# A change to a kernel

A Trainium2 kernel in raw Bass. Each change is traced through the code before it is run; then its result is given, and at the end why.

## The inputs

The reference program's inputs, by name, type and shape:

~~~text
dense_ctx: float32 [2048, 16]
ids: int32 [2048, 27]
tbl_0: float32 [1250, 128]
tbl_1: float32 [1250, 128]
tbl_2: float32 [125000, 128]
tbl_3: float32 [1250, 128]
tbl_4: float32 [1000, 128]
tbl_5: float32 [1000, 128]
tbl_6: float32 [12500, 128]
tbl_7: float32 [1250, 128]
tbl_8: float32 [1000, 128]
tbl_9: float32 [12500, 128]
tbl_10: float32 [1000, 128]
tbl_11: float32 [1000, 128]
tbl_12: float32 [12500, 128]
tbl_13: float32 [1250, 128]
tbl_14: float32 [1250, 128]
tbl_15: float32 [1250, 128]
tbl_16: float32 [12500, 128]
tbl_17: float32 [1000, 128]
tbl_18: float32 [12500, 128]
tbl_19: float32 [12500, 128]
tbl_20: float32 [1000, 128]
tbl_21: float32 [12500, 128]
tbl_22: float32 [1250, 128]
tbl_23: float32 [1000, 128]
tbl_24: float32 [1000, 128]
tbl_25: float32 [1000, 128]
tbl_26: float32 [12500, 128]
W_top1: float32 [367, 512]
b_top1: float32 [512]
W_top2: float32 [512, 256]
b_top2: float32 [256]
W_top3: float32 [256, 1]
~~~

## The kernel

This version passes the check below.

~~~python
import concourse.bass as bass
from concourse import mybir
from contextlib import ExitStack
import numpy as np
P = 128
FEATURES = 27
DIM = 128
DENSE = 16
HALVES = 2
MACRO = HALVES * P
N_ONE_HOT = 9
def feature_order(table_rows):
    smallest = sorted(range(len(table_rows)), key=lambda f: (table_rows[f], f))[:N_ONE_HOT]
    one_hot = sorted(smallest)
    return [f for f in range(len(table_rows)) if f not in one_hot], one_hot
def pair_rows(order):
    rows = []
    for j in range(1, len(order)):
        for i in range(j):
            lo, hi = min(order[i], order[j]), max(order[i], order[j])
            rows.append(hi * (hi - 1) // 2 + lo)
    return rows
def build(nc, dense, ids, ids_t, tables, w1, b1, w2, b2, w3, out):
    f32, f32r, i32 = mybir.dt.float32, mybir.dt.float32r, mybir.dt.int32
    ALU, ACT = mybir.AluOpType, mybir.ActivationFunctionType
    batch = ids.shape[0]
    MACROS = batch // MACRO
    gathered, one_hot = feature_order([t.shape[0] for t in tables])
    NG, NO = len(gathered), len(one_hot)
    CHUNKS = 8
    ROWS_P = tables[one_hot[0]].shape[0] // CHUNKS
    HID1, HID2 = w2.shape
    NI = FEATURES - 1
    BLOCK = 32
    NJ = FEATURES - 1
    QUADS = P // 4
    BANK = 512
    BANKS = 2
    QB = QUADS // BANKS
    PAIRS = FEATURES * NJ // 2
    K1 = PAIRS + DENSE + 1
    KC = -(-K1 // P)
    K_LAST = K1 - (KC - 1) * P
    N1, N2 = HID1 // P, HID2 // P
    XP, OHR = 4, 8
    TB = -(-NG // 4)
    UPM = 2 * TB + NO
    GROUPS = ([(0, 1)] if NO % 2 else []) + [(k, 2) for k in range(NO % 2, NO, 2)]
    STEPS = [(k, n, c) for k, n in GROUPS for c in range(CHUNKS)]
    OPM = len(STEPS)
    AHEAD = GROUPS[1][0]
    MIDDLE = 2 * OHR
    HEAD = OHR
    EARLY = GROUPS[len(GROUPS) // 2][0]
    EARLY = GROUPS[len(GROUPS) // 2][0]
    ACT_PACKS = 18
    STAGES = 4
    EARLY_ROWS = 4 * (TB - 1)
    ID_PARTS = [(0, GROUPS[0][1]), (GROUPS[1][0], GROUPS[2][0]), (GROUPS[2][0], NO)]
    assert N2 == 2 and OPM % OHR == 0 and QB * NJ <= BANK and QUADS == BLOCK
    ctx = ExitStack()
    with ctx:
        def sb(name, shape, dt=f32):
            return ctx.enter_context(nc.sbuf_tensor(name, shape, dt))
        def sem(name):
            return ctx.enter_context(nc.semaphore(name))
        ident = sb("ident", [P, P])
        first_row = sb("first_row", [P, 1])
        table_hi = [sb(f"table_hi{k}", [P, CHUNKS, DIM], f32r) for k in range(NO)]
        table_lo = [sb(f"table_lo{k}", [P, CHUNKS, DIM], f32r) for k in range(NO)]
        index = [sb(f"index{h}", [P, FEATURES], i32) for h in range(HALVES)]
        rows = [sb(f"rows{h}", [P, NG * DIM]) for h in range(HALVES)]
        id_rows = sb("id_rows", [P, NO, MACRO], i32)
        id_steps = sb("id_steps", [P, NO, MACRO])
        hot = [sb(f"hot{s}", [P, 2, MACRO], f32r) for s in range(OHR)]
        waiting = sb("waiting", [P, NO, P])
        emb = [sb(f"emb{h}", [P, QUADS, 4, FEATURES]) for h in range(HALVES)]
        byj = sb("byj", [P, HALVES, NJ, BLOCK])
        free = [emb[1][:, :, :, :].rearrange("p q s f -> p (q s f)")[:, i * CHUNKS * DIM:(i + 1) * CHUNKS * DIM]
                for i in range(STAGES - 1)]
        free += [byj[:, :, :, :].rearrange("p h j i -> p (h j i)")[:, 0:CHUNKS * DIM]]
        stage = [f.rearrange("p (c d) -> p c d", c=CHUNKS) for f in free]
        feats = sb("feats", [P, HALVES, K1])
        feats_t = sb("feats_t", [P, KC, MACRO])
        w1_sb = sb("w1_sb", [P, KC, HID1])
        w2_sb = sb("w2_sb", [P, N1, HID2])
        b2_sb = sb("b2_sb", [P, N2])
        w3_sb = sb("w3_sb", [P, N2])
        h1 = sb("h1", [P, N1, MACRO])
        h2 = sb("h2", [P, N2, MACRO])
        ones = sb("ones", [P, 1])
        weighed_h2 = sb("weighed_h2", [P, MACRO])
        y_row = sb("y_row", [1, MACRO])
        look = [ctx.enter_context(nc.psum_tensor(f"look{i}", [P, BANK], f32)) for i in range(XP)]
        prod = ctx.enter_context(nc.psum_tensor("prod", [P, BANKS, BANK], f32))
        mlp = [ctx.enter_context(nc.psum_tensor(f"mlp{i}", [P, BANK], f32)) for i in range(2)]
        half_banks = [[mlp[1], mlp[0]], [look[0], look[1]]]
        zeroed = sem("zeroed")
        consts_made = sem("consts_made")
        pads_set = sem("pads_set")
        weights_in = sem("weights_in")
        stage_in = [sem(f"stage_in{s}") for s in range(STAGES)]
        hi_made = sem("hi_made")
        lo_made = sem("lo_made")
        index_in = [sem(f"index_in{h}") for h in range(HALVES)]
        gather_open = sem("gather_open")
        rows_in = [sem(f"rows_in{h}") for h in range(HALVES)]
        last_rows_in = [sem(f"last_rows_in{h}") for h in range(HALVES)]
        first_ids_in = [sem(f"first_ids_in{i}") for i in range(len(ID_PARTS) - 1)]
        ids_in = sem("ids_in")
        steps_made = sem("steps_made")
        hot_made = sem("hot_made")
        hot_used = sem("hot_used")
        turned_rows = sem("turned_rows")
        look_read = sem("look_read")
        joined = sem("joined")
        prod_full = sem("prod_full")
        blocks_turned = sem("blocks_turned")
        pairs_packed = sem("pairs_packed")
        last_packed = sem("last_packed")
        dense_in = sem("dense_in")
        turned_full = sem("turned_full")
        turned_read = sem("turned_read")
        l1_full, l1_read = sem("l1_full"), sem("l1_read")
        l2_full, l2_read = sem("l2_full"), sem("l2_read")
        h2_half_weighed = sem("h2_half_weighed")
        h2_weighed = sem("h2_weighed")
        l3_full, l3_read = sem("l3_full"), sem("l3_read")
        y_out = sem("y_out")
        N_WEIGHTS = KC + 4
        block = ctx.enter_context(nc.Block())
        def is_first(m):
            return isinstance(m, int) and m == 0
        def uses(m):
            return NO + m * UPM
        def rows_at(m, h):
            return 0 if h == 0 else TB if is_last(m) else TB + EARLY
        def table_at(k):
            return TB + k if k < EARLY else 2 * TB + k
        def use_before(m, v):
            if v >= XP:
                return uses(m) + (v - XP + 1)
            if is_first(m):
                return max(k for k in range(NO) if k % XP == v % XP) + 1
            return uses(m - 1) + (max(x for x in range(UPM) if x % XP == v % XP) + 1)
        def is_last(m):
            return isinstance(m, int) and m == MACROS - 1
        def over_macros(engine, body, last_body=None):
            body(0)
            body(1)
            with engine.Fori(2, MACROS - 1) as m:
                body(m)
            (last_body or body)(MACROS - 1)
        @block.sync
        def _(sp):
            def load_index(m, h):
                if not is_first(m):
                    sp.wait_ge(turned_rows, (m - 1) * (2 * TB) + (h + 1) * TB)
                sp.dma_start(index[h][:, :], ids[bass.ds(m * MACRO + h * P, P), :]).then_inc(index_in[h], 16)
            def load_first_ids(i):
                first, last = ID_PARTS[i]
                sp.dma_start(id_rows[0:ROWS_P, first:last, :],
                             ids_t[0:1, first:last, :].broadcast_to([ROWS_P, last - first, MACRO])).then_inc(
                                 first_ids_in[i] if i < len(ID_PARTS) - 1 else ids_in, 16)
            def load_ids(m):
                sp.wait_ge(steps_made, m + (len(ID_PARTS) - 1))
                sp.dma_start(id_rows[0:ROWS_P, :, :],
                             ids_t[bass.ds(m, 1), :, :].broadcast_to([ROWS_P, NO, MACRO])).then_inc(ids_in, 16)
            def load_stage(k):
                if k >= STAGES:
                    sp.wait_ge(lo_made, k - STAGES + 1)
                sp.dma_start(stage[k % STAGES][0:ROWS_P, :, :],
                             tables[one_hot[k]].rearrange("(p c) d -> p c d", c=CHUNKS)
                             ).then_inc(stage_in[k % STAGES], 16)
            def load_weights():
                for c in range(KC):
                    n = P if c < KC - 1 else K_LAST - 1
                    sp.dma_start(w1_sb[0:n, c, :], w1[c * P:c * P + n, :]).then_inc(weights_in, 16)
                sp.dma_start(w1_sb[K_LAST - 1:K_LAST, KC - 1, :], b1).then_inc(weights_in, 16)
                sp.dma_start(w2_sb[:, :, :], w2.rearrange("(c p) n -> p c n", p=P)).then_inc(weights_in, 16)
                sp.dma_start(b2_sb[:, :], b2).then_inc(weights_in, 16)
                sp.dma_start(w3_sb[:, :], w3).then_inc(weights_in, 16)
            def store_y(u, halves=0):
                sp.wait_ge(l3_read, u + halves)
                sp.dma_start(out[bass.ds((u - 1) * MACRO, MACRO), :].rearrange("b o -> o b"),
                             y_row[0:1, :]).then_inc(y_out, 16)
            def macro(m, ids=True):
                if ids:
                    load_ids(m + 2)
                load_index(m + 1, 0)
                if not isinstance(m, int) or m >= 2:
                    store_y(m - 1)
                load_index(m + 1, 1)
            load_index(0, 0)
            load_stage(0)
            load_first_ids(0)
            load_stage(1)
            load_stage(2)
            load_first_ids(1)
            load_index(0, 1)
            load_stage(3)
            load_first_ids(2)
            for k in range(4, NO):
                load_stage(k)
            load_ids(1)
            load_weights()
            macro(0)
            macro(1)
            with sp.Fori(2, MACROS - 2) as m:
                macro(m)
            macro(MACROS - 2, ids=False)
            store_y(MACROS - 2)
            store_y(MACROS - 1)
            store_y(MACROS, halves=1)
            sp.wait_ge(y_out, 16 * MACROS)
        @block.gpsimd
        def _(pool):
            nc.gpsimd.memset(ident[:, :], 0.0).then_inc(zeroed, 1)
            nc.gpsimd.iota(first_row[:, :], pattern=[[0, 1]], base=0, channel_multiplier=CHUNKS,
                           allow_small_or_imprecise_dtypes=True).then_inc(consts_made, 1)
            pool.wait_ge(zeroed, 1)
            nc.gpsimd.affine_select(out=ident[:, :], in_=ident[:, :], compare_op=ALU.not_equal, fill=1.0,
                                    base=0, pattern=[[-1, P]], channel_multiplier=1).then_inc(consts_made, 1)
            def gather_macro(m):
                for h in range(HALVES):
                    pool.wait_ge(index_in[h], m * 16 + 16)
                    if not is_first(m):
                        pool.wait_ge(turned_rows, (m - 1) * (2 * TB) + (h + 1) * TB)
                    pool.sem_inc(gather_open, 1)
                    for g, f in enumerate(gathered):
                        nc.gpsimd.indirect_dma_start(
                            out=rows[h][:, g * DIM:(g + 1) * DIM], out_offset=None, in_=tables[f],
                            in_offset=bass.IndirectOffsetOnAxis(ap=index[h][:, f:f + 1], axis=0),
                        ).then_inc(rows_in[h] if g < EARLY_ROWS else last_rows_in[h], 16)
            over_macros(pool, gather_macro)
        @block.tensor
        def _(pe):
            pe.wait_ge(consts_made, 2)
            pe.wait_ge(pads_set, 3)
            def open_look(m, v):
                pe.wait_ge(look_read, use_before(m, v))
                return look[v % XP]
            def turn_rows(m, h):
                pe.wait_ge(rows_in[h], (m + 1) * (16 * EARLY_ROWS))
                for t in range(TB):
                    if t == TB - 1:
                        pe.wait_ge(last_rows_in[h], (m + 1) * (16 * (NG - EARLY_ROWS)))
                    bank = open_look(m, rows_at(m, h) + t)
                    for g in range(min(4, NG - 4 * t)):
                        at = (4 * t + g) * DIM
                        last = nc.tensor.transpose(bank[:, g * P:(g + 1) * P], rows[h][:, at:at + DIM], ident[:, :])
                    last.then_inc(turned_rows, 1)
            def look_up(m, open_bank, first_table, last_table):
                for x, (k, n, c) in enumerate(STEPS):
                    if not first_table <= k < last_table:
                        continue
                    if c == 0:
                        bank = [open_bank(k + i) for i in range(n)]
                        if is_first(m):
                            pe.wait_ge(lo_made, k + n)
                    pe.wait_ge(hot_made, m * OPM + (x + 1))
                    for i in range(n):
                        seen = hot[x % OHR][0:ROWS_P, i, :]
                        nc.tensor.matmul(bank[i][:, 0:MACRO], table_hi[k + i][0:ROWS_P, c, :], seen,
                                         start=(c == 0), stop=False)
                        last = nc.tensor.matmul(bank[i][:, 0:MACRO], table_lo[k + i][0:ROWS_P, c, :], seen,
                                                start=False, stop=(c == CHUNKS - 1))
                    last.then_inc(hot_used, 1)
            def first_bank_of(k):
                if k >= XP:
                    pe.wait_ge(look_read, k - XP + 1)
                return look[k % XP]
            def products(m, h, first_quad=0, last_quad=QUADS):
                if not (is_first(m) and h == 0) and first_quad == 0:
                    pe.wait_ge(blocks_turned, m * 2 + h)
                for q in range(first_quad, last_quad):
                    bank = prod[:, q // QB, 0:NJ * QB].rearrange("p (j q) -> p j q", q=QB)
                    for s in range(4):
                        last = nc.tensor.matmul(bank[BLOCK * s:BLOCK * s + NI, :, q % QB],
                                                emb[h][:, q, s, 0:NI], emb[h][:, q, s, 1:FEATURES],
                                                start=True, stop=True, tile_position=(0, BLOCK * s))
                if last_quad == QUADS:
                    last.then_inc(prod_full, 1)
            def turn_chunk(c, h, bank, at):
                n = min(P, K1 - c * P)
                return nc.tensor.transpose(bank[0:n, at:at + P], feats[:, h, c * P:c * P + n], ident[:, :])
            def unit1(bank, at, n, lo, hi):
                for c in range(KC):
                    k = P if c < KC - 1 else K_LAST
                    done = nc.tensor.matmul(bank[:, at:at + hi - lo], w1_sb[0:k, c, n * P:(n + 1) * P],
                                            feats_t[0:k, c, lo:hi], start=(c == 0), stop=(c == KC - 1))
                return done
            def unit2(bank, at, n, lo, hi):
                for c in range(N1):
                    done = nc.tensor.matmul(bank[:, at:at + hi - lo], w2_sb[:, c, n * P:(n + 1) * P],
                                            h1[:, c, lo:hi], start=(c == 0), stop=(c == N1 - 1))
                return done
            def turn_feats(u, first=False):
                pe.wait_ge(pairs_packed, u)
                pe.wait_ge(dense_in, u * 16)
                for c in range(KC):
                    if c == 2 and not first:
                        pe.wait_ge(l3_read, u - 1)
                    for h in range(HALVES):
                        last = turn_chunk(c, h, mlp[c // 2], (c % 2) * MACRO + h * P)
                    if c % 2 == 1 or c == KC - 1:
                        last.then_inc(turned_full, 1)
            def layer1(u):
                pe.wait_ge(turned_read, u * 2)
                for n in range(N1):
                    last = unit1(mlp[n // 2], (n % 2) * MACRO, n, 0, MACRO)
                    if n % 2 == 1:
                        last.then_inc(l1_full, 1)
            def layer2(u):
                pe.wait_ge(l1_read, u * 2)
                for n in range(N2):
                    last = unit2(mlp[0], n * MACRO, n, 0, MACRO)
                last.then_inc(l2_full, 1)
            def layer3(u):
                pe.wait_ge(h2_weighed, u)
                nc.tensor.matmul(mlp[1][0:1, 0:MACRO], ones[:, :], weighed_h2[:, :],
                                 start=True, stop=True).then_inc(l3_full, 1)
            def turn_half(h):
                pe.wait_ge(pairs_packed, MACROS + h)
                if h == 1:
                    pe.wait_ge(last_packed, 1)
                pe.wait_ge(dense_in, MACROS * 16)
                for c in range(KC):
                    last = turn_chunk(c, h, half_banks[h][0], c * P)
                last.then_inc(turned_full, 1)
            def layer1_half(h):
                pe.wait_ge(turned_read, (MACROS - 1) * 2 + (h + 1))
                for n in range(N1):
                    last = unit1(half_banks[h][1], n * P, n, h * P, (h + 1) * P)
                last.then_inc(l1_full, 1)
            def layer2_half(h):
                pe.wait_ge(l1_read, (MACROS - 1) * 2 + (h + 1))
                for n in range(N2):
                    last = unit2(half_banks[h][0], n * P, n, h * P, (h + 1) * P)
                last.then_inc(l2_full, 1)
            def layer3_half(h):
                pe.wait_ge(l2_read, MACROS + h)
                for c in range(N2):
                    last = nc.tensor.matmul(half_banks[h][1][0:1, 0:P], w3_sb[:, c:c + 1], h2[:, c, h * P:(h + 1) * P],
                                            start=(c == 0), stop=(c == N2 - 1))
                last.then_inc(l3_full, 1)
            def open_tile1(m):
                pe.wait_ge(look_read, uses(m) + (rows_at(m, 1) + TB))
                pe.wait_ge(joined, m + 1)
            def macro(m):
                first = is_first(m)
                turn_rows(m, 0)
                if not isinstance(m, int) or m >= 2:
                    layer3(m - 1)
                look_up(m + 1, lambda k: open_look(m, table_at(k)), 0, AHEAD)
                pe.wait_ge(look_read, uses(m) + TB)
                products(m, 0)
                if not first:
                    turn_feats(m, isinstance(m, int) and m == 1)
                look_up(m + 1, lambda k: open_look(m, table_at(k)), AHEAD, EARLY)
                if not first:
                    if isinstance(m, int):
                        pe.wait_ge(weights_in, 16 * N_WEIGHTS)
                    layer1(m)
                turn_rows(m, 1)
                if not first:
                    layer2(m)
                look_up(m + 1, lambda k: open_look(m, table_at(k)), EARLY, NO)
                open_tile1(m)
                products(m, 1)
            def last_macro(m):
                turn_rows(m, 0)
                layer3(m - 1)
                pe.wait_ge(look_read, uses(m) + TB)
                products(m, 0, 0, QUADS // 2)
                turn_feats(m)
                products(m, 0, QUADS // 2, QUADS)
                layer1(m)
                turn_rows(m, 1)
                layer2(m)
                turn_half(0)
                open_tile1(m)
                products(m, 1)
                pe.wait_ge(turned_read, (MACROS - 1) * 2 + 1)
                layer3(m)
                layer1_half(0)
                turn_half(1)
                layer1_half(1)
                pe.wait_ge(l3_read, m)
                layer2_half(0)
                layer2_half(1)
                layer3_half(0)
                layer3_half(1)
            look_up(0, first_bank_of, 0, NO)
            over_macros(pe, macro, last_macro)
        def pack(copy, halves, j):
            at = j * (j - 1) // 2
            return copy(feats[:, halves[0]:halves[1], at:at + j], byj[:, halves[0]:halves[1], j - 1, 0:j])
        @block.scalar
        def _(act):
            def load_dense(m):
                if not is_first(m):
                    act.wait_ge(turned_full, m * 2)
                act.dma_start(feats[:, :, PAIRS:PAIRS + DENSE],
                              dense[bass.ds(m * MACRO, MACRO), :].rearrange("(h p) e -> p h e", p=P)
                              ).then_inc(dense_in, 16)
            def round_tables(k, n):
                for t in range(k, k + n):
                    act.wait_ge(stage_in[t % STAGES], 16 * (t // STAGES + 1))
                    nc.scalar.copy(table_hi[t][0:ROWS_P, :, :], stage[t % STAGES][0:ROWS_P, :, :]).then_inc(hi_made, 1)
            def copy_turned(m, h):
                for t in range(TB):
                    n = min(4, NG - 4 * t)
                    act.wait_ge(turned_rows, m * (2 * TB) + (h * TB + t + 1))
                    nc.scalar.copy(emb[h][:, :, :, 4 * t:4 * t + n].rearrange("p q s f -> p f s q"),
                                   look[(rows_at(m, h) + t) % XP][:, 0:n * P].rearrange("p (f s q) -> p f s q", s=4, q=QUADS)
                                   ).then_inc(look_read, 1)
            def copy_looked_up(m, bank_of, first_table, last_table):
                if first_table == 0 and not is_first(m):
                    act.wait_ge(joined, m)
                    act.wait_ge(prod_full, m * 2 - 1)
                for g, (k, n) in enumerate(GROUPS):
                    if not first_table <= k < last_table:
                        continue
                    if is_first(m) and g + 2 < len(GROUPS):
                        round_tables(*GROUPS[g + 2])
                    act.wait_ge(hot_used, m * OPM + (g + 1) * CHUNKS)
                    for i in range(k, k + n):
                        bank = look[bank_of(i) % XP]
                        nc.scalar.copy(emb[0][:, :, :, NG + i].rearrange("p q s -> p s q"),
                                       bank[:, 0:P].rearrange("p (s q) -> p s q", s=4))
                        nc.scalar.copy(waiting[:, i, :], bank[:, P:MACRO]).then_inc(look_read, 1)
            def relu1(u):
                for i in range(2):
                    act.wait_ge(l1_full, u * 2 + (i - 1))
                    nc.scalar.activation(h1[:, 2 * i:2 * i + 2, :].rearrange("p n b -> p (n b)"),
                                         mlp[i][:, :], ACT.Relu).then_inc(l1_read, 1)
            def relu2(u):
                if not (isinstance(u, int) and u == 1):
                    act.wait_ge(h2_weighed, u - 1)
                act.wait_ge(l2_full, u)
                for n in range(N2):
                    done = nc.scalar.activation(h2[:, n, :], mlp[0][:, n * MACRO:(n + 1) * MACRO], ACT.Relu,
                                                bias=b2_sb[:, n:n + 1])
                done.then_inc(l2_read, 1)
            def relu1_half(h):
                act.wait_ge(l1_full, (MACROS - 1) * 2 + (h + 1))
                nc.scalar.activation(h1[:, :, h * P:(h + 1) * P],
                                     half_banks[h][1][:, 0:N1 * P].rearrange("p (n b) -> p n b", n=N1),
                                     ACT.Relu).then_inc(l1_read, 1)
            def relu2_half(h):
                act.wait_ge(h2_weighed, MACROS - 1)
                act.wait_ge(l2_full, MACROS + h)
                for n in range(N2):
                    done = nc.scalar.activation(h2[:, n, h * P:(h + 1) * P], half_banks[h][0][:, n * P:(n + 1) * P],
                                                ACT.Relu, bias=b2_sb[:, n:n + 1])
                done.then_inc(l2_read, 1)
            def macro(m):
                first = is_first(m)
                copy_turned(m, 0)
                if not first:
                    load_dense(m)
                copy_looked_up(m + 1, table_at, 0, EARLY)
                if not first:
                    relu1(m)
                copy_turned(m, 1)
                if not first:
                    if isinstance(m, int):
                        act.wait_ge(weights_in, 16 * N_WEIGHTS)
                    relu2(m)
                copy_looked_up(m + 1, table_at, EARLY, NO)
            def last_macro(m):
                copy_turned(m, 0)
                load_dense(m)
                relu1(m)
                copy_turned(m, 1)
                relu2(m)
                act.wait_ge(blocks_turned, MACROS * 2)
                for j in range(ACT_PACKS, NJ + 1):
                    done = pack(nc.scalar.copy, (1, 2), j)
                done.then_inc(last_packed, 1)
                relu1_half(0)
                relu1_half(1)
                relu2_half(0)
                relu2_half(1)
            load_dense(0)
            for group in GROUPS[:2]:
                round_tables(*group)
            copy_looked_up(0, lambda k: k, 0, NO)
            over_macros(act, macro, last_macro)
        @block.vector
        def _(dve):
            nc.vector.memset(prod[:, :, :], 0.0).then_inc(pads_set, 1)
            nc.vector.memset(feats[:, :, K1 - 1:K1], 1.0).then_inc(pads_set, 1)
            nc.vector.memset(ones[:, :], 1.0).then_inc(pads_set, 1)
            dve.wait_ge(consts_made, 2)
            def compare_from(tables, made):
                first, last = tables
                nc.vector.tensor_scalar(id_steps[0:ROWS_P, first:last, :], id_rows[0:ROWS_P, first:last, :],
                                        first_row[0:ROWS_P, 0:1], None, ALU.subtract).then_inc(steps_made, 1)
                dve.wait_ge(steps_made, made)
            def make_first_steps(i):
                if i < len(ID_PARTS) - 1:
                    dve.wait_ge(first_ids_in[i], 16)
                else:
                    dve.wait_ge(ids_in, 16)
                compare_from(ID_PARTS[i], i + 1)
            def make_steps(m):
                dve.wait_ge(ids_in, m * 16 + 16)
                dve.wait_ge(hot_made, m * OPM)
                compare_from((0, NO), m + len(ID_PARTS))
            def make_rest(k, n):
                for t in range(k, k + n):
                    dve.wait_ge(hi_made, t + 1)
                    nc.vector.tensor_tensor(table_lo[t][0:ROWS_P, :, :], stage[t % STAGES][0:ROWS_P, :, :],
                                            table_hi[t][0:ROWS_P, :, :].bitcast(f32),
                                            ALU.subtract).then_inc(lo_made, 1)
            def make_hot(m, first_step, last_step):
                for x in range(first_step, last_step):
                    k, n, c = STEPS[x]
                    if is_first(m) and c == 0:
                        make_rest(k, n)
                        for i, (first, _) in enumerate(ID_PARTS):
                            if k == first:
                                make_first_steps(i)
                    if not (is_first(m) and x < OHR):
                        dve.wait_ge(hot_used, m * OPM + (x - OHR + 1))
                    nc.vector.tensor_scalar(hot[x % OHR][0:ROWS_P, 0:n, :], id_steps[0:ROWS_P, k:k + n, :],
                                            float(c), None, ALU.is_equal).then_inc(hot_made, 1)
            def copy_feats_t(u):
                dve.wait_ge(turned_full, u * 2 - 1)
                nc.vector.tensor_copy(feats_t[:, 0:2, :].rearrange("p c b -> p (c b)"), mlp[0][:, :]).then_inc(turned_read, 1)
                dve.wait_ge(turned_full, u * 2)
                nc.vector.tensor_copy(feats_t[0:K_LAST, 2, :], mlp[1][0:K_LAST, 0:MACRO]).then_inc(turned_read, 1)
            def copy_half(h):
                dve.wait_ge(turned_full, (MACROS - 1) * 2 + (h + 1))
                bank = half_banks[h][0]
                nc.vector.tensor_copy(feats_t[:, 0:2, h * P:(h + 1) * P],
                                      bank[:, 0:2 * P].rearrange("p (c b) -> p c b", c=2))
                nc.vector.tensor_copy(feats_t[0:K_LAST, 2, h * P:(h + 1) * P],
                                      bank[0:K_LAST, 2 * P:3 * P]).then_inc(turned_read, 1)
            def turn_blocks(m, h):
                dve.wait_ge(prod_full, m * 2 + (h + 1))
                if h == 0 and not is_first(m):
                    dve.wait_ge(pairs_packed, m)
                nc.vector.transpose(byj[:, h, :, :],
                                    prod[:, :, 0:NJ * QB].rearrange("p b (j q) -> p j b q", q=QB)
                                    ).then_inc(blocks_turned, 1)
            def pack_pairs(tiles, halves, end):
                dve.wait_ge(blocks_turned, tiles)
                for j in range(1, end):
                    done = pack(nc.vector.tensor_copy, halves, j)
                done.then_inc(pairs_packed, 1)
            def join_waiting(m):
                dve.wait_ge(look_read, uses(m))
                if not is_first(m):
                    dve.wait_ge(prod_full, m * 2)
                nc.vector.tensor_copy(emb[1][:, :, :, NG:FEATURES].rearrange("p q s f -> p f s q"),
                                      waiting[:, :, :].rearrange("p f (s q) -> p f s q", s=4)).then_inc(joined, 1)
            def weigh_h2(u):
                dve.wait_ge(l2_read, u)
                nc.vector.tensor_scalar(weighed_h2[:, :], h2[:, 0, :], w3_sb[:, 0:1], None, ALU.mult
                                        ).then_inc(h2_half_weighed, 1)
                dve.wait_ge(h2_half_weighed, u)
                nc.vector.scalar_tensor_tensor(weighed_h2[:, :], h2[:, 1, :], w3_sb[:, 1:2], weighed_h2[:, :],
                                               ALU.mult, ALU.add).then_inc(h2_weighed, 1)
            def copy_y(u, first=False):
                if not first:
                    dve.wait_ge(y_out, u * 16 - 16)
                dve.wait_ge(l3_full, u)
                nc.vector.tensor_copy(y_row[0:1, :], mlp[1][0:1, 0:MACRO]).then_inc(l3_read, 1)
            def copy_half_y(h):
                dve.wait_ge(l3_full, MACROS + h)
                if h == 0:
                    dve.wait_ge(y_out, (MACROS - 1) * 16)
                nc.vector.tensor_copy(y_row[0:1, h * P:(h + 1) * P], half_banks[h][1][0:1, 0:P]).then_inc(l3_read, 1)
            def tile_starts(m):
                if not is_first(m):
                    turn_blocks(m - 1, 1)
                    pack_pairs(m * 2, (0, 2), NJ + 1)
                if not isinstance(m, int) or m >= 2:
                    copy_y(m - 1, isinstance(m, int) and m == 2)
                join_waiting(m)
                if not is_last(m):
                    make_hot(m + 1, HEAD, MIDDLE)
                if not is_first(m):
                    copy_feats_t(m)
            def macro(m, steps=True):
                tile_starts(m)
                turn_blocks(m, 0)
                make_hot(m + 1, MIDDLE, OPM)
                if not is_first(m):
                    weigh_h2(m)
                if steps:
                    make_steps(m + 2)
                    make_hot(m + 2, 0, HEAD)
            make_hot(0, 0, OPM)
            make_steps(1)
            make_hot(1, 0, HEAD)
            for m in range(3):
                macro(m)
            with dve.Fori(3, MACROS - 2) as m:
                macro(m)
            macro(MACROS - 2, steps=False)
            tile_starts(MACROS - 1)
            turn_blocks(MACROS - 1, 0)
            pack_pairs(MACROS * 2 - 1, (0, 1), NJ + 1)
            copy_half(0)
            weigh_h2(MACROS - 1)
            turn_blocks(MACROS - 1, 1)
            pack_pairs(MACROS * 2, (1, 2), ACT_PACKS)
            copy_y(MACROS - 1)
            copy_half(1)
            copy_half_y(0)
            copy_half_y(1)
def kernel(**inputs):
    import concourse.bacc as bacc
    from concourse.bass_utils import run_bass_kernel_spmd
    nc = bacc.Bacc("TRN2", target_bir_lowering=False, num_devices=1)
    arrays = {}
    def give(name, array):
        array = np.ascontiguousarray(array)
        arrays[f"in_{name}"] = array
        return nc.dram_tensor(f"in_{name}", array.shape, mybir.dt.from_np(array.dtype), kind="ExternalInput").ap()
    tables = [np.asarray(inputs[f"tbl_{f}"]) for f in range(FEATURES)]
    gathered, one_hot = feature_order([t.shape[0] for t in tables])
    w1 = np.asarray(inputs["W_top1"])
    pairs = FEATURES * (FEATURES - 1) // 2
    rows = pair_rows(gathered + one_hot) + list(range(pairs, w1.shape[0]))
    ids = np.asarray(inputs["ids"])
    out = nc.dram_tensor("out_0", (ids.shape[0], 1), mybir.dt.float32, kind="ExternalOutput").ap()
    build(nc, give("dense", inputs["dense_ctx"]), give("ids", ids), give("ids_t", ids[:, one_hot].reshape(-1, MACRO, len(one_hot)).transpose(0, 2, 1)),
          [give(f"tbl_{f}", t) for f, t in enumerate(tables)],
          give("w1", w1[rows]), give("b1", np.asarray(inputs["b_top1"]).reshape(1, -1)),
          give("w2", inputs["W_top2"]), give("b2", np.asarray(inputs["b_top2"]).reshape(-1, P).T),
          give("w3", np.asarray(inputs["W_top3"]).reshape(-1, P).T), out)
    return run_bass_kernel_spmd(nc, [arrays], core_ids=[0]).results[0]["out_0"]
~~~

## The check

Each version is built for the chip and then run in the instruction-level simulator with its race detector on. The run must end, and the outputs must be finite and agree with the reference within bounds. A version can fail by a data race, a semaphore race, a deadlock, NaN or inf, wrong values, a read of memory that it has not written, or a refusal by the build. The simulator fills memory that was never written with NaN and refuses most reads of bytes that still belong to an earlier tile. The race detector takes semaphore waits and drains, with what follows from them, as order. Queue order serves between TensorE's matmuls and transposes, except in the row-tile case below; on another engine it does not order a compute instruction's write after an earlier compute instruction's read, whatever the distance. It also counts as data races, when nothing orders them, two engines on one PSUM bank and 32-partition quadrant, reads included; two matmuls from different row tiles of one tiling mode into one bank and quadrant; and two Pool instructions in which different Q7 cores both read or both write the same 16 partitions, the cores being counted from each operand's start partition. A wait on an engine's compute instruction covers its earlier compute instructions. Most reads of SBUF or PSUM bytes last written under another tensor's name are refused, padding included.

## Change 1, to the kernel above

~~~diff
--- before.py
+++ after.py
@@ -94,7 +94,7 @@
         look = [ctx.enter_context(nc.psum_tensor(f"look{i}", [P, BANK], f32)) for i in range(XP)]
         prod = ctx.enter_context(nc.psum_tensor("prod", [P, BANKS, BANK], f32))
         mlp = [ctx.enter_context(nc.psum_tensor(f"mlp{i}", [P, BANK], f32)) for i in range(2)]
-        half_banks = [[mlp[1], mlp[0]], [look[0], look[1]]]
+        half_banks = [[mlp[1], mlp[0], look[2]], [look[0], look[1], look[3]]]
         zeroed = sem("zeroed")
         consts_made = sem("consts_made")
         pads_set = sem("pads_set")
@@ -336,7 +336,7 @@
             def layer2_half(h):
                 pe.wait_ge(l1_read, (MACROS - 1) * 2 + (h + 1))
                 for n in range(N2):
-                    last = unit2(half_banks[h][0], n * P, n, h * P, (h + 1) * P)
+                    last = unit2(half_banks[h][2], n * P, n, h * P, (h + 1) * P)
                 last.then_inc(l2_full, 1)
             def layer3_half(h):
                 pe.wait_ge(l2_read, MACROS + h)
@@ -376,20 +376,18 @@
                 turn_feats(m)
                 products(m, 0, QUADS // 2, QUADS)
                 layer1(m)
+                layer2(m)
                 turn_rows(m, 1)
-                layer2(m)
                 turn_half(0)
                 open_tile1(m)
                 products(m, 1)
-                pe.wait_ge(turned_read, (MACROS - 1) * 2 + 1)
+                layer1_half(0)
                 layer3(m)
-                layer1_half(0)
                 turn_half(1)
+                layer2_half(0)
                 layer1_half(1)
-                pe.wait_ge(l3_read, m)
-                layer2_half(0)
+                layer3_half(0)
                 layer2_half(1)
-                layer3_half(0)
                 layer3_half(1)
             look_up(0, first_bank_of, 0, NO)
             over_macros(pe, macro, last_macro)
@@ -452,7 +450,7 @@
                 act.wait_ge(h2_weighed, MACROS - 1)
                 act.wait_ge(l2_full, MACROS + h)
                 for n in range(N2):
-                    done = nc.scalar.activation(h2[:, n, h * P:(h + 1) * P], half_banks[h][0][:, n * P:(n + 1) * P],
+                    done = nc.scalar.activation(h2[:, n, h * P:(h + 1) * P], half_banks[h][2][:, n * P:(n + 1) * P],
                                                 ACT.Relu, bias=b2_sb[:, n:n + 1])
                 done.then_inc(l2_read, 1)
             def macro(m):
@@ -479,10 +477,9 @@
                 for j in range(ACT_PACKS, NJ + 1):
                     done = pack(nc.scalar.copy, (1, 2), j)
                 done.then_inc(last_packed, 1)
-                relu1_half(0)
-                relu1_half(1)
-                relu2_half(0)
-                relu2_half(1)
+                for h in range(HALVES):
+                    relu1_half(h)
+                    relu2_half(h)
             load_dense(0)
             for group in GROUPS[:2]:
                 round_tables(*group)
@@ -609,8 +606,8 @@
             weigh_h2(MACROS - 1)
             turn_blocks(MACROS - 1, 1)
             pack_pairs(MACROS * 2, (1, 2), ACT_PACKS)
+            copy_half(1)
             copy_y(MACROS - 1)
-            copy_half(1)
             copy_half_y(0)
             copy_half_y(1)
 def kernel(**inputs):
~~~

### Trace

1. The diff, hunk by hunk. Write M for MACROS and L = M-1.
 - `half_banks` gains a third entry per half: look[2] for half 0, look[3] for half 1.
 - `layer2_half` writes `half_banks[h][2]`, so half 0 goes from mlp[1] to look[2] and half 1 from look[0] to look[3].
 - PE `last_macro`: `layer2(m)` moves before `turn_rows(m, 1)`. The wait `turned_read >= 2L+1` is dropped. `layer1_half(0)` (writes mlp[0]) moves before `layer3(m)` (writes mlp[1]). `layer2_half(0)` moves before `layer1_half(1)`. The wait `l3_read >= m` is dropped. `layer3_half(0)` moves before `layer2_half(1)`.
 - `relu2_half` reads `half_banks[h][2]`.
 - ACT tail: relu1_half(h) and relu2_half(h) alternate by half.
 - DVE tail: `copy_half(1)` moves before `copy_y(MACROS - 1)`.

2. Constants. There are 27 features, NO = 9, NG = 18, TB = 5. KC = ceil((351+16+1)/128) = 3, K_LAST = 112. `relu1` covers h1 in two pairs, so N1 = 4; N2 = 2. A 4·128 = 512 column output fills one bank, and layer2_half uses 256 columns. The shapes fit.

3. Banks look[2] and look[3]. In the last macro `rows_at(L, 1)` is 5, so turn_rows(L,1) uses v = 5..9, which are look 1, 2, 3, 0, 1. Could a reader of look[2] or look[3] still be active? `open_tile1` waits `look_read >= uses(m) + (rows_at(m, 1) + TB)` = uses+10, the last copy of copy_turned(L,1). All ten are read before layer2_half. Both new targets are free.

4. layer2(L) moved earlier. It waits `l1_read >= u * 2` = 2L, so both relu1 reads of mlp[0] and mlp[1] are done and h1 is written. It writes mlp[0][:, 0:512] and raises l2_full to L. ACT runs relu1, copy_turned(L,1), relu2, and PE next runs turn_rows(L,1), which copy_turned(L,1) needs. That order makes progress.

5. turn_half(0) writes mlp[1][:, 0:384]. The relu1 read of mlp[1] is covered by that same l1_read wait. The copy_y(M-2) read of mlp[1] is covered by `pe.wait_ge(l3_read, u - 1)` in turn_feats(L). This bank is clean.

6. layer1_half(0) now comes before layer3(L). It writes `half_banks[0][1]` = mlp[0], columns 0..511. The previous content is layer2(L)'s result, which ACT reads in relu2(L): `nc.scalar.activation(h2[:, n, :], mlp[0][:, n * MACRO:(n + 1) * MACRO], ...)`, followed by l2_read reaching L. Which PE wait before layer1_half(0) covers that read? In the old order it was layer3(L)'s `pe.wait_ge(h2_weighed, u)`: weigh_h2(L) begins with `dve.wait_ge(l2_read, u)`. That wait now comes after layer1_half(0).

7. The remaining PE waits between layer2(L) and layer1_half(0), one at a time:
 - turn_rows(L,1): rows_in and last_rows_in come from gather DMAs, and in `gather_macro` Pool waits only on index_in and turned_rows. Its look_read values stay at or below uses+10, and these increments belong to copies placed before relu2(L) on ACT.
 - turn_half(0): `pairs_packed >= M` is DVE's `pack_pairs(MACROS * 2 - 1, (0, 1), NJ + 1)`; `dense_in >= 16M` is the DMA issued before relu1(L).
 - open_tile1: look_read uses+10 is copy_turned(L,1)'s last copy, just ahead of relu2(L). joined >= M is join_waiting(L), which waits look_read >= uses(L) and prod_full.
 - products(L,1): blocks_turned >= 2L+1 is turn_blocks(L,0).
 - layer1_half(0): `turned_read >= (MACROS - 1) * 2 + (h + 1)` = 2L+1 is copy_half(0).

8. Could DVE carry the order indirectly? Up to copy_half(0) the tail is tile_starts(L), turn_blocks(L,0), pack_pairs, copy_half(0). Their waits are prod_full, blocks_turned, pairs_packed, y_out, l3_full, look_read and turned_full. The latest l2_read wait there is weigh_h2(L-1), for value L-1. weigh_h2(L) comes after copy_half(0). So DVE supplies nothing about relu2(L), and neither does ACT: relu2(L) is its first instruction after copy_turned(L,1).

9. Result for mlp[0]: relu2(L) reads it on ScalarE and layer1_half(0) writes the same bytes from TensorE, with no chain between them. It is a write after a read across engines, in one bank and all four quadrants. The Trainium skill's PSUM page asks for semaphore guarding by bank and quadrant, and engines run independently. In practice products(L,1) may delay PE long enough, but that is not order.

10. Other places. layer3(L) overwrites mlp[1] after copy_half(0) has read it, since layer1_half(0) waits turned_read 2L+1 earlier on PE. The dropped l3_read wait guarded layer2_half(0) on mlp[1], which it no longer writes. layer3_half(0) writes mlp[0][0:1] after relu1_half(0)'s read, covered by layer2_half(0)'s `l1_read >= 2L+1`. layer3_half(1) writes look[1] after relu1_half(1), covered by layer2_half(1)'s l1_read 2L+2.

11. h2 and counts. relu2_half(0) waits h2_weighed >= M-1, so weigh_h2(L) has read h2. The halves of h1 are separate columns, and relu1_half(0) waits l1_full 2L+1, after layer2(L) on PE. l1_full, l2_full and l3_full still rise in the waited order. For copy_y(L): l3_full = L comes before turn_half(1), so copy_half(1) first does not starve it. PE never waits on copy_y(L). The chain turn_half(1), copy_half(1), layer1_half(1), relu1_half(1), layer2_half(1) progresses. No cycle is found.

12. Weighing. Only one fault appears, and it holds on every schedule as a missing order: the mlp[0] read in relu2(M-1) against the write in layer1_half(0). Values would probably still be right, so the race detector is expected to report it first. The forecast is a data race.

Verdict before the run: it fails with a data race (chance of passing: 4 in 100).

### Result

The version failed with a data race.

~~~text
PsumBankConflict: PSUM bank conflict (core 0): PE WRITE(mlp0) and the earlier Activation READ(mlp0) both use PSUM bank 6, partitions 0-31, and nothing orders them: the earlier instruction is Activation instruction #269 and engine PE is only synchronized with Activation instructions through #267.
Prior Instruction I-3249 : ACT Activation out=[dt.float32@h2_set+256:[[512, 128], [1, 256]]] in=[dt.float32@mlp0_set+256:[[512, 128], [1, 256]], dt.float32@b2_sb_set+1:[[2, 128], [1, 1]], 1, 0] func=ActivationFunctionType.Relu  update:S[l2_read]++1
Current Instruction I-2905 :  PE Matmult wait:S[turned_read]>=15 out=[dt.float32@mlp0_set:[[512, 128], [1, 128]]] in=[dt.float32@feats_t_set:[[768, 128], [1, 128]], dt.float32@w1_sb_set:[[1536, 128], [1, 128]]] start_tensor_calc=True stop_tensor_calc=False tile_size=(128, 128) tile_position=(0, 0) 
~~~

## Trying a fix

Steps 6 to 9 found this fault. Instruction #269 is the second activation of `relu2(7)`, reading mlp0 from column 256. The matmult waiting for `turned_read` >= 15 opens `layer1_half(0)`. PE is synchronized only through #267, so PE must wait for `l2_read` >= 7 first.

~~~diff
--- before.py
+++ after.py
@@ -382,4 +382,5 @@
                 open_tile1(m)
                 products(m, 1)
+                pe.wait_ge(l2_read, m)
                 layer1_half(0)
                 layer3(m)
~~~

The increment of `l2_read` to MACROS - 1 sits on the second activation of `relu2`, so the wait covers both reads of mlp[0]. The new risk is a deadlock, but `relu2` needs only `layer2(m)`, earlier on PE, and `weigh_h2` of the macro before. Later increments of `l2_read` follow the counted ones on ScalarE. The reordered tail could still hide a second race, though its bank reuse, `h2`, `y_row` and counts appear covered. Chance of passing: 92 in 100.

The patched version passed the check.

The run confirms that the reported pair is now ordered and that no second fault shows in the check; the patched version was not run on a chip. The wait cures the fault and gives up only the overlap of `layer1_half(0)` with `relu2`; the reordered tail stays. The same wait before `products(m, 1)` would also do, but would hold that back. "needs only `layer2(m)`" leaves out `turn_rows(m, 1)`, also earlier on PE, which `copy_turned(m, 1)` needs ahead of `relu2` on ScalarE.

## Why change 1 failed

A PSUM bank may be rewritten by TensorE only after a wait, direct or through another engine, that covers the last read of it by ScalarE or VectorE, and the Trainium skill's PSUM page counts that by bank and quadrant. In the passing kernel `layer3`, standing first, supplied it through `weigh_h2`.

A chip would be exposed too: that page reports a collision error and mostly wrong data for overlapping readers. Whether the accesses would meet in time was not run.

The trace in hindsight. The forecast of a data race was right. Steps 6 to 9 decided it, and they hold: step 6 named the lost protection, and steps 7 and 8 went through the remaining PE and DVE waits, none of which reaches `relu2(L)`. That one added wait sufficed for the patched version to pass supports the closures of steps 10 and 11 on the other banks and on progress, as far as the check goes.

To carry over. When a matmul that reuses a PSUM bank is moved ahead of another PE step, list the waits inside the step it overtakes and check whether one of them was what ordered the bank's last reader on ScalarE or VectorE, even through a third engine.
